# A change to a kernel

A Trainium2 kernel in raw Bass. Each change is traced through the code before it is run; then its result is given, and at the end why.

## The inputs

From the reference program:

~~~python
kernel_name = 'mk_perceiver_d1_seqx_r4_9c0083'
~~~

The reference program's inputs, by name, type and shape:

~~~text
x: float32 [2, 256, 256]
ctx_1024: float32 [2, 4096, 256]
L0_xattn_w_q: float32 [256, 1024]
L0_xattn_w_k: float32 [256, 1024]
L0_xattn_w_v: float32 [256, 1024]
L0_xattn_w_o: float32 [1024, 256]
L0_attn_Wq: float32 [256, 1024]
L0_attn_Wkv: float32 [256, 2048]
L0_attn_Wo: float32 [1024, 256]
L0_attn_pre_proj: float32 [16, 16]
L0_attn_post_proj: float32 [16, 16]
L0_attn_mem_k: float32 [16, 16, 64]
L0_attn_mem_v: float32 [16, 16, 64]
L0_ffn_w_gate: float32 [768, 256]
L0_ffn_w_up: float32 [768, 256]
L0_ffn_w_down: float32 [256, 768]
~~~

## The kernel

This version passes the check below. Parts that the changes do not touch are left out, as marked.

~~~python
from contextlib import ExitStack
import concourse.bass as bass
from concourse import mybir
F32 = mybir.dt.float32
F32R = mybir.dt.float32r
ALU = mybir.AluOpType
ACT = mybir.ActivationFunctionType
X = mybir.AxisListType.X
P = 128
BATCH, SEQ, D = 2, 256, 256
CTX = 4096
HEADS, DH = 16, 64
INNER = HEADS * DH
TOK_TILES = BATCH * SEQ // P
QT = SEQ // P
DC = D // P
PAIRS = HEADS // 2
SCALE = DH ** -0.5
EPS = 1e-5
class Resources:
    def __init__(self, nc, stack):
        self.nc, self.stack = nc, stack
    def sbuf(self, name, shape, dtype=F32):
        return self.stack.enter_context(self.nc.sbuf_tensor(name, shape, dtype))
    def psum(self, name, shape, dtype=F32):
        return self.stack.enter_context(self.nc.psum_tensor(name, shape, dtype))
    def sem(self, name):
        return self.stack.enter_context(self.nc.semaphore(name))
def wait_past(eng, sem, value):
    if not isinstance(value, int) or value > 0:
        eng.wait_ge(sem, value)
NORMALISED = 3 * TOK_TILES
# ... lines 33 to 46 left out
def invert_std(pool, moments, power, chain, inverse_std):
    pool.memset(power[:, :], -0.5).then_inc(inverse_std, 1)
    pool.wait_ge(chain, 2 * TOK_TILES)
    pool.tensor_scalar(moments[:, :, 1], moments[:, :, 1], EPS, None, ALU.add).then_inc(inverse_std, 1)
    pool.wait_ge(inverse_std, 2)
    pool.tensor_tensor(moments[:, :, 1], moments[:, :, 1], power[:, :], ALU.pow).then_inc(inverse_std, 1)
def cross_attention(nc, x, ctx_in, w_q, w_k, w_v, w_o, x_res, ident):
    CHUNK = 512
    STEPS = CTX // CHUNK
    KT = CHUNK // P
    LOAD = 4
    LOADS = CTX // P // LOAD
    HALF = CTX // P // 2
    PAIR = 2 * DH
    V_TILES = HALF // STEPS
    A, B = 0, 1
    with ExitStack() as stack:
# ... lines 64 to 99 left out
        SLOTS = 1 + len(more_rows)
# ... lines 101 to 128 left out
        max_chain = r.sem("max_chain")
        maxT_made = r.sem("maxT_made")
        max_ready = r.sem("max_ready")
        scores_made = r.sem("scores_made")
        exp_done = r.sem("exp_done")
        sum_done = r.sem("sum_done")
        fold_done = r.sem("fold_done")
        pv_done = r.sem("pv_done")
        den_made = r.sem("den_made")
        recip_done = r.sem("recip_done")
        outT_ready = r.sem("outT_ready")
        y_made = r.sem("y_made")
        y_added = r.sem("y_added")
        def v_before(b, i):
            return b * (PAIRS + 1) * STEPS + (0 if is_first(i) else (i + 1) * STEPS)
        def v_pieces(b, i, parity, j):
            for_next = not (isinstance(i, int) and i == PAIRS - 1)
            if is_first(i):
                return [(2 * j, parity, for_next), (2 * j + 1, 1 - parity, False)]
            return [(j, parity, for_next)]
        def v_bank(m):
            return (v_ps, out_ps)[m % 2]
        def slot_of(n):
            slots = [m % SLOTS if m < LOADS else 0 for m in range(n + 1)]
            return slots[n], slots[:n].count(slots[n])
        def rows_of(n):
            slot = slot_of(n)[0]
            return ctx_rows[:, :, :] if slot == 0 else more_rows[slot - 1]
        def load_before(n):
            return max(m for m in range(n) if slot_of(m)[0] == slot_of(n)[0])
        def pairs_of_batch(eng, b, body):
            body(b * PAIRS, b, 0, 0)
            with eng.Fori(0, PAIRS // 2 - 2) as k:
                for parity in (1, 0):
                    i = k * 2 + (2 - parity)
                    body(b * PAIRS + i, b, i, parity)
            for i in range(PAIRS - 3, PAIRS):
                body(b * PAIRS + i, b, i, i % 2)
        def context_banks(n):
            return [k_ps[c][:, :] if n >= LOADS else scores[n % 2][:, c, :] for c in range(DC)]
        def context_high(act, n):
            act.wait_ge(ctxT_made, n + 1)
            for c, bank in enumerate(context_banks(n)):
                act.activation(ctxT_hi[:, c, n % LOADS * CHUNK:(n % LOADS + 1) * CHUNK], bank, ACT.Copy
                               ).then_inc(ctx_high, 1)
        def context_low(dve, n):
            keys = slice(n % LOADS * CHUNK, (n % LOADS + 1) * CHUNK)
            for c, bank in enumerate(context_banks(n)):
                dve.wait_ge(ctx_high, DC * n + c + 1)
                dve.tensor_tensor(ctxT_lo[:, c, keys], bank, ctxT_hi[:, c, keys].bitcast(F32), ALU.subtract
                                  ).then_inc(ctx_low, 1)
        def next_group(b, i, j):
            last_pair = isinstance(i, int) and i == PAIRS - 1 and b < BATCH - 1
            return (b + 1) * LOADS + j - 1 if last_pair and j > 0 else None
        def is_first(it):
            return isinstance(it, int) and it == 0
        def stays_in_batch(i):
            return not (isinstance(i, int) and i == PAIRS - 1)
        def last_batch(b, i):
            return b - 1 if is_first(i) else b
        x_tiles = x.rearrange("b (t p) d -> p (b t) d", p=P)
        ctx_tiles = ctx_in.rearrange("b (p t) d -> b p t d", p=P)
        block = stack.enter_context(nc.Block())
        @block.sync
        def _(sp):
            def load_weights(i):
                widths = (PAIR, PAIR, PAIR if isinstance(i, int) and i == PAIRS - 1 else 2 * PAIR)
                for n, (w, width) in enumerate(zip((w_q, w_k, w_v), widths)):
                    sp.dma_start(w_raw[:, :, n * PAIR:n * PAIR + width],
                                 w[:, bass.ds(i * PAIR, width)].rearrange("(c p) n -> p c n", p=P)
                                 ).then_inc(w_loaded, 16)
            sp.dma_start(x_res[:, :, :], x_tiles).then_inc(x_loaded, 16)
            for b in range(BATCH):
                for n in range(b * LOADS, (b + 1) * LOADS):
                    slot, before = slot_of(n)
                    if before > 0:
                        sp.wait_ge(ctxT_made, load_before(n) + 1)
                    tiles = slice(n % LOADS * LOAD, (n % LOADS + 1) * LOAD)
                    sp.dma_start(rows_of(n), ctx_tiles[b, :, tiles, :]).then_inc(ctx_loaded[slot], 16)
                    if n == SLOTS - 1:
                        load_weights(0)
                def body(it, b, i, parity):
                    wait_past(sp, w_low, it)
                    wait_past(sp, wq_copied, it)
                    if not is_first(it):
                        load_weights(i)
                    wait_past(sp, y_made, it)
                    sp.dma_start(wo_pair[:, :], w_o[bass.ds(i * P, P), :]).then_inc(wo_loaded, 16)
                pairs_of_batch(sp, b, body)
        @block.gpsimd
        def _(pool):
            pool.memset(ident[:, :], 0.0).then_inc(ident_made, 1)
            pool.wait_ge(ident_made, 1)
            pool.affine_select(out=ident[:, :], in_=ident[:, :], compare_op=ALU.not_equal, fill=1.0, base=0,
                               pattern=[[-1, P]], channel_multiplier=1).then_inc(ident_made, 1)
            pool.memset(ones[:, :], 1.0).then_inc(consts_ready, 1)
            pool.memset(neg_max[:, :, :], 0.0).then_inc(consts_ready, 1)
            invert_std(pool, moments, power, norm_chain, inverse_std)
            pool.wait_ge(norm_chain, NORMALISED)
            pool.memset(k_ones[DH:P, A, :].bitcast(F32), 0.0).then_inc(consts_ready, 1)
            pool.wait_ge(consts_ready, 3)
            pool.memset(k_ones[0:DH, B, :].bitcast(F32), 0.0).then_inc(consts_ready, 1)
            pool.wait_ge(consts_ready, 4)
            pool.memset(k_ones[0:1, B, :].bitcast(F32), 1.0).then_inc(consts_ready, 1)
            def body(it, b, i, parity):
                pool.wait_ge(w_high, it + 1)
                pool.tensor_tensor(w_lo[:, :, :], w_raw[:, :, PAIR:], w_hi[:, :, :].bitcast(F32),
                                   ALU.subtract).then_inc(w_low, 1)
                pool.wait_ge(w_low, it + 1)
                for j in range(STEPS):
                    keys = slice(j * CHUNK, (j + 1) * CHUNK)
                    pool.wait_ge(k_staged, STEPS * it + j + 1)
                    pool.wait_ge(k_high, 2 * (STEPS * it + j) + 2)
                    staged = k_staged_rows[j % 2]
                    pool.tensor_tensor(k_split[DH:P, A, keys], staged[0:DH], k_split[0:DH, A, keys].bitcast(F32),
                                       ALU.subtract).then_inc(k_low, 1)
                    pool.tensor_tensor(k_split[0:DH, B, keys], staged[DH:P], k_split[DH:P, B, keys].bitcast(F32),
                                       ALU.subtract).then_inc(k_low, 1)
                pool.wait_ge(k_low, 2 * STEPS * (it + 1))
            pool.wait_ge(consts_ready, 5)
            for b in range(BATCH):
                pairs_of_batch(pool, b, body)
        @block.scalar
        def _(act):
            def split_weights(it, b, i):
                act.wait_ge(w_loaded, 48 * it + 48)
                wait_past(act, v_made, v_before(b, i))
                act.activation(w_hi[:, :, :], w_raw[:, :, PAIR:], ACT.Copy).then_inc(w_high, 1)
                act.activation(wq_pair[:, :, :], w_raw[:, :, 0:PAIR], ACT.Copy).then_inc(wq_copied, 1)
            def copy_v(b, i, parity, j):
                for m, half, for_next in v_pieces(b, i, parity, j):
                    act.wait_ge(v_made, v_before(b, i) + m + 1)
                    src = v_bank(m)[:, :].rearrange("p (t d) -> p t d", t=V_TILES)
                    tiles = slice(j * V_TILES, (j + 1) * V_TILES)
                    if for_next:
                        act.activation(v_far[:, parity, tiles, :], src[:, :, PAIR:2 * PAIR], ACT.Copy)
                    own = v_near[:, tiles, :] if half == parity else v_far[:, half, tiles, :]
                    act.activation(own, src[:, :, 0:PAIR], ACT.Copy).then_inc(v_copied, 1)
            def high_queries(it):
                act.wait_ge(q_made, it + 1)
                for h in (A, B):
                    for half in (0, DH):
                        act.activation(q_twice[half:half + DH, h, :], v_ps[h * DH:(h + 1) * DH, 0:SEQ],
                                       ACT.Copy).then_inc(q_high, 1)
            def high_keys(it, j):
                keys = slice(j * CHUNK, (j + 1) * CHUNK)
                act.wait_ge(k_made, STEPS * it + j + 1)
                ps = k_ps[j % 2]
                act.activation(k_split[0:DH, A, keys], ps[0:DH, :], ACT.Copy).then_inc(k_high, 1)
                act.activation(k_split[DH:P, B, keys], ps[DH:P, :], ACT.Copy).then_inc(k_high, 1)
            def stage_keys(it, j):
                if j >= 2:
                    act.wait_ge(k_low, 2 * (STEPS * it + j - 1))
                elif not is_first(it):
                    act.wait_ge(sum_done, 2 * STEPS * it - 2)
                    act.wait_ge(pv_done, STEPS * it - 1)
                act.activation(k_staged_rows[j % 2], k_ps[j % 2][:, :], ACT.Copy).then_inc(k_staged, 1)
            def body(it, b, i, parity):
                if is_first(i):
                    if b > 0:
                        split_weights(it, b, i)
                    high_queries(it)
                for j in range(STEPS + 1):
                    if j < STEPS:
                        keys = slice(j * CHUNK, (j + 1) * CHUNK)
                        if j > 0 or is_first(i):
                            high_keys(it, j)
                        stage_keys(it, j)
                    if j > 0:
                        keys = slice((j - 1) * CHUNK, j * CHUNK)
                        act.wait_ge(k_high, 2 * (STEPS * it + j))
                        act.activation(k_ones[0:DH, A, keys], k_split[0:DH, A, keys].bitcast(F32), ACT.Copy
                                       ).then_inc(k_copied, 1)
                        act.activation(k_ones[DH:P, B, keys], k_split[DH:P, B, keys].bitcast(F32), ACT.Copy
                                       ).then_inc(k_copied, 1)
                    if j > 3:
                        copy_v(b, i, parity, j - 4)
                copy_v(b, i, parity, STEPS - 3)
                copy_v(b, i, parity, STEPS - 2)
                act.wait_ge(maxT_made, it + 1)
                act.activation(q_low_max[DH:P, A, :], k_ps[0][DH:P, 0:SEQ], ACT.Copy).then_inc(max_ready, 1)
                for j in range(STEPS):
                    for h in (A, B):
                        n = 2 * (STEPS * it + j) + h
                        act.wait_ge(scores_made, n + 1)
                        if j == 0 and h == A:
                            act.wait_ge(k_low, 2 * STEPS * (it + 1))
                        if j >= 2 or not is_first(it):
                            act.wait_ge(sum_done, n - 3)
                            act.wait_ge(pv_done, STEPS * it + j - 1)
                        act.activation(probs[:, j % 2, h, :], flat_scores[h], ACT.Exp, scale=SCALE
                                       ).then_inc(exp_done, 1)
                    if j == 0:
                        copy_v(b, i, parity, STEPS - 1)
                    if j == 3 and stays_in_batch(i):
                        split_weights(it + 1, b, i + 1)
                    if next_group(b, i, j) is not None:
                        context_high(act, next_group(b, i, j))
                if stays_in_batch(i):
                    high_queries(it + 1)
                    high_keys(it + 1, 0)
                if next_group(b, i, STEPS) is not None:
                    context_high(act, next_group(b, i, STEPS))
            for b in range(BATCH):
                if b == 0:
                    for n in range(LOADS):
                        context_high(act, n)
                        if n == LOADS - 3:
                            split_weights(0, 0, 0)
                    act.wait_ge(consts_ready, 5)
                    act.activation(k_ones[DH:DH + 1, A, :], ones[DH:DH + 1, 0:1].to_broadcast([1, CTX]), ACT.Copy
                                   ).then_inc(ones_a, 1)
                pairs_of_batch(act, b, body)
        @block.vector
        def _(dve):
            dve.wait_ge(x_loaded, 16)
            normalise_rows(dve, x_res, xn, stats, moments, norm_chain, inverse_std)
            def divide(before):
                dve.wait_ge(den_made, before + 1)
                dve.reciprocal(recip, out_ps[:, 0:SEQ]).then_inc(recip_done, 1)
                dve.wait_ge(recip_done, before + 1)
                wait_past(dve, y_made, before)
                dve.tensor_tensor(outT[:, :], out_ps[:, SEQ:2 * SEQ], recip, ALU.mult).then_inc(outT_ready, 1)
            def add_output(before, b):
                dve.wait_ge(y_made, before + 1)
                dst = x_res[:, b * QT:(b + 1) * QT, :]
                dve.tensor_tensor(dst, dst, out_ps[:, :].rearrange("p (t d) -> p t d", t=QT), ALU.add
                                  ).then_inc(y_added, 1)
            def body(it, b, i, parity):
                def low_queries():
                    dve.wait_ge(q_high, 4 * it + 4)
                    dve.tensor_tensor(q_low_max[0:DH, A, :], v_ps[0:DH, 0:SEQ], q_twice[0:DH, A, :].bitcast(F32),
                                      ALU.subtract).then_inc(q_low, 1)
                    dve.tensor_tensor(q_low_max[DH:P, B, :], v_ps[DH:P, 0:SEQ], q_twice[DH:P, B, :].bitcast(F32),
                                      ALU.subtract).then_inc(q_low, 1)
                for j in range(STEPS + 1):
                    if j == 1 and not is_first(it):
                        divide(it - 1)
                    if j > 0:
                        for h in (A, B):
                            dve.wait_ge(pre_made, 2 * (STEPS * it + j - 1) + h + 1)
                            dve.tensor_reduce(step_max[:, :, 1 - h, j - 1], scores[h][:, :, :], X, ALU.max
                                              ).then_inc(max_done, 1)
                    if j == 2:
                        low_queries()
                    if j == 3 and not is_first(it):
                        add_output(it - 1, last_batch(b, i))
                dve.wait_ge(max_done, 2 * STEPS * (it + 1))
                dve.tensor_reduce(row_max[:, :, :], step_max[:, :, :, :], X, ALU.max).then_inc(max_chain, 1)
                dve.wait_ge(max_chain, 2 * it + 1)
                if is_first(it):
                    dve.wait_ge(consts_ready, 2)
                dve.tensor_scalar(neg_max[:, :, 0:P:DH], row_max[:, :, :], -1.0, None, ALU.mult
                                  ).then_inc(max_chain, 1)
                dve.wait_ge(maxT_made, it + 1)
                dve.tensor_copy(q_low_max[0:DH, B, :], k_ps[0][0:DH, 0:SEQ]).then_inc(max_ready, 1)
                for j in range(STEPS):
                    for h in (A, B):
                        n = 2 * (STEPS * it + j) + h
                        dve.wait_ge(exp_done, n + 1)
                        if j == 0:
                            dve.tensor_copy(prob_sum[:, h, :], probs[:, 0, h, :]).then_inc(sum_done, 1)
                        else:
                            dve.wait_ge(sum_done, n - 1)
                            dve.tensor_tensor(prob_sum[:, h, :], prob_sum[:, h, :], probs[:, j % 2, h, :], ALU.add
                                              ).then_inc(sum_done, 1)
                    if next_group(b, i, j) is not None:
                        context_low(dve, next_group(b, i, j))
                dve.wait_ge(sum_done, 2 * STEPS * (it + 1))
                half = KT * SEQ // 2
                dve.tensor_tensor(prob_sum[:, :, 0:half], prob_sum[:, :, 0:half], prob_sum[:, :, half:2 * half],
                                  ALU.add).then_inc(fold_done, 1)
                dve.wait_ge(fold_done, 2 * it + 1)
                dve.tensor_tensor(prob_sum[:, :, 0:SEQ], prob_sum[:, :, 0:SEQ], prob_sum[:, :, SEQ:2 * SEQ],
                                  ALU.add).then_inc(fold_done, 1)
                if next_group(b, i, STEPS) is not None:
                    context_low(dve, next_group(b, i, STEPS))
            for b in range(BATCH):
                for n in range(LOADS if b == 0 else 0):
                    context_low(dve, n)
                    if n == 3:
                        for c in range(DC):
                            dve.wait_ge(xT_made, c + 1)
                            dve.tensor_copy(xnT[:, c, :], k_ps[c][:, :]).then_inc(xT_copied, 1)
                pairs_of_batch(dve, b, body)
            divide(BATCH * PAIRS - 1)
            add_output(BATCH * PAIRS - 1, BATCH - 1)
        @block.tensor
        def _(pe):
            mm = pe.matmul
            pe.wait_ge(ident_made, 2)
            def transpose_context(n):
                slot, before = slot_of(n)
                pe.wait_ge(ctx_loaded[slot], 16 * (before + 1))
                if n >= LOADS:
                    pe.wait_ge(ctx_low, DC * n)
                elif n >= 2:
                    pe.wait_ge(ctx_low, DC * (n - 1))
                for t in range(LOAD):
                    for c in range(DC):
                        last = pe.transpose(context_banks(n)[c][:, t * P:(t + 1) * P],
                                            rows_of(n)[:, t, c * P:(c + 1) * P], ident[:, :])
                last.then_inc(ctxT_made, 1)
            def transpose_x():
                pe.wait_ge(norm_chain, NORMALISED)
                for c in range(DC):
                    for t in range(TOK_TILES):
                        last = pe.transpose(k_ps[c][:, t * P:(t + 1) * P], xn[:, t, c * P:(c + 1) * P], ident[:, :])
                    last.then_inc(xT_made, 1)
            def project_q(it, b):
                pe.wait_ge(wq_copied, it + 1)
                for c in range(DC):
                    last = mm(v_ps[:, 0:SEQ], wq_pair[:, c, :], xnT[:, c, b * SEQ:(b + 1) * SEQ],
                              start=(c == 0), stop=(c == DC - 1))
                last.then_inc(q_made, 1)
            def passes_of():
                return [(w, s, c) for w, s in ((w_hi, ctxT_lo), (w_lo, ctxT_hi), (w_hi, ctxT_hi)) for c in range(DC)]
            def project_k(it, j):
                passes = passes_of()
                for n, (w, s, c) in enumerate(passes):
                    last = mm(k_ps[j % 2][:, :], w[:, c, 0:PAIR], s[:, c, j * CHUNK:(j + 1) * CHUNK],
                              start=(n == 0), stop=(n == len(passes) - 1))
                last.then_inc(k_made, 1)
            def project_v(it, b, i, parity, j, tiles=None):
                passes = passes_of()
                pieces = v_pieces(b, i, parity, j)
                todo = [(piece, t) for piece in pieces for t in range(V_TILES)]
                if tiles is not None:
                    todo = todo[len(todo) // 2:] if tiles else todo[:len(todo) // 2]
                for (m, half, for_next), t in todo:
                    if t == 0 and m == 0:
                        pe.wait_ge(q_low, 2 * it + 2)
                    elif t == 0 and m == 1:
                        wait_past(pe, y_added, it)
                    elif t == 0:
                        pe.wait_ge(v_copied, v_before(b, i) + m - 1)
                    width = 2 * PAIR if for_next else PAIR
                    tile = half * HALF + j * V_TILES + t
                    for n, (w, s, c) in enumerate(passes):
                        last = mm(v_bank(m)[:, t * 2 * PAIR:t * 2 * PAIR + width], s[:, c, tile * P:(tile + 1) * P],
                                  w[:, c, PAIR:PAIR + width], start=(n == 0), stop=(n == len(passes) - 1))
                    if t == V_TILES - 1:
                        last.then_inc(v_made, 1)
            def scores_for_max(it, j):
                keys = slice(j * CHUNK, (j + 1) * CHUNK)
                for h in (A, B):
                    pe.wait_ge(k_low, 2 * (STEPS * it + j) + h + 1)
                    if j > 0:
                        pe.wait_ge(max_done, 2 * (STEPS * it + j - 1) + h + 1)
                    else:
                        wait_past(pe, exp_done, 2 * STEPS * it)
                    for qt in range(QT):
                        last = mm(scores[h][:, qt, :], q_twice[:, h, qt * P:(qt + 1) * P], k_split[:, h, keys],
                                  start=True, stop=True)
                    last.then_inc(pre_made, 1)
            def scores_by_keys(it, j, h):
                if j > 0:
                    pe.wait_ge(exp_done, 2 * (STEPS * it + j - 1) + h + 1)
                for t in range(KT):
                    keys = slice((j * KT + t) * P, (j * KT + t + 1) * P)
                    out = flat_scores[h][:, t * SEQ:(t + 1) * SEQ]
                    mm(out, k_split[:, h, keys], q_twice[:, h, :], start=True, stop=False)
                    last = mm(out, k_ones[:, h, keys], q_low_max[:, h, :], start=False, stop=True)
                last.then_inc(scores_made, 1)
            def product_with_v(it, b, i, parity, j):
                if j == 0:
                    pe.wait_ge(v_copied, v_before(b, i) + len(v_pieces(b, i, parity, 0)) * STEPS)
                pe.wait_ge(exp_done, 2 * (STEPS * it + j) + 2)
                for t in range(KT):
                    half, tile = (j * KT + t) // HALF, (j * KT + t) % HALF
                    v = v_near[:, tile, :] if half == parity else v_far[:, 1 - parity, tile, :]
                    for h in (A, B):
                        last = mm(out_ps[h * DH:(h + 1) * DH, SEQ:2 * SEQ], v[:, h * DH:(h + 1) * DH],
                                  probs[:, j % 2, h, t * SEQ:(t + 1) * SEQ],
                                  start=(j == 0 and t == 0), stop=(j == STEPS - 1 and t == KT - 1))
                last.then_inc(pv_done, 1)
            def sum_over_keys(it):
                pe.wait_ge(fold_done, 2 * it + 2)
                for h in (A, B):
                    last = mm(out_ps[h * DH:(h + 1) * DH, 0:SEQ], ones[:, :], prob_sum[:, h, 0:SEQ],
                              start=True, stop=True)
                last.then_inc(den_made, 1)
            def project_output(it):
                pe.wait_ge(outT_ready, it + 1)
                pe.wait_ge(wo_loaded, 16 * (it + 1))
                for qt in range(QT):
                    last = mm(out_ps[:, qt * D:(qt + 1) * D], outT[:, qt * P:(qt + 1) * P], wo_pair[:, :],
                              start=True, stop=True)
                last.then_inc(y_made, 1)
            def body(it, b, i, parity):
                if is_first(i):
                    project_q(it, b)
                for j in range(STEPS):
                    if j >= 2:
                        pe.wait_ge(k_staged, STEPS * it + j - 1)
                    if is_first(i):
                        pe.wait_ge(w_low, it + 1)
                        pe.wait_ge(ctx_low, DC * (j + 1 if b == 0 else (b + 1) * LOADS))
                    if j > 0 or is_first(i):
                        project_k(it, j)
                    if j == (0 if is_first(i) else 1) and not is_first(it):
                        sum_over_keys(it - 1)
                    if j == 2 and is_first(i):
                        pe.wait_ge(ctx_low, DC * (b + 1) * LOADS)
                    if j > 1:
                        if j == 2:
                            pe.wait_ge(q_high, 4 * it + 4)
                        scores_for_max(it, j - 2)
                    if j == 3 and not is_first(it):
                        project_output(it - 1)
                    if j > 3:
                        project_v(it, b, i, parity, j - 4)
                scores_for_max(it, STEPS - 2)
                project_v(it, b, i, parity, STEPS - 4)
                scores_for_max(it, STEPS - 1)
                project_v(it, b, i, parity, STEPS - 3)
                project_v(it, b, i, parity, STEPS - 2)
                if is_first(it):
                    pe.wait_ge(consts_ready, 5)
                    pe.wait_ge(ones_a, 1)
                pe.wait_ge(max_chain, 2 * it + 2)
                for qt in range(QT):
                    last = pe.transpose(k_ps[0][:, qt * P:(qt + 1) * P], neg_max[:, qt, :], ident[:, :])
                last.then_inc(maxT_made, 1)
                project_v(it, b, i, parity, STEPS - 1, tiles=0)
                pe.wait_ge(q_low, 2 * it + 2)
                pe.wait_ge(max_ready, 2 * it + 2)
                pe.wait_ge(k_copied, 2 * STEPS * (it + 1))
                for j in range(STEPS):
                    for h in (A, B):
                        scores_by_keys(it, j, h)
                    if j == 0:
                        project_v(it, b, i, parity, STEPS - 1, tiles=1)
                    if j > 0:
                        product_with_v(it, b, i, parity, j - 1)
                    if next_group(b, i, j) is not None:
                        transpose_context(next_group(b, i, j))
                if stays_in_batch(i):
                    project_q(it + 1, b)
                    pe.wait_ge(w_low, it + 2)
                    project_k(it + 1, 0)
                product_with_v(it, b, i, parity, STEPS - 1)
                if next_group(b, i, STEPS) is not None:
                    transpose_context(next_group(b, i, STEPS))
            for b in range(BATCH):
                for n in range(LOADS if b == 0 else 0):
                    transpose_context(n)
                    if n == 2:
                        transpose_x()
                if b == 0:
                    pe.wait_ge(xT_copied, DC)
                pairs_of_batch(pe, b, body)
            sum_over_keys(BATCH * PAIRS - 1)
            project_output(BATCH * PAIRS - 1)
MEM = 16
KEYS = MEM + SEQ
ROWS = P // HEADS
GPS = 2
STEP_ROWS = GPS * ROWS
SA_STEPS = SEQ // STEP_ROWS
RING = 3
LOW = -3.0e38
PADDED = MEM + SEQ
SECOND = P // STEP_ROWS - 1
TAIL = KEYS - 2 * P
TAIL_ROWS = 32
FF = 768
FC = FF // P
BLOCK = 32
NB = FF * D // P // BLOCK
W_MAX = 2.0 ** 3 - 1.0
ROUND = 1.5 * 2.0 ** 23
TINY = 1e-12
WT_BANKS = FF * D // P // 512
GATE, UP, DOWN = range(3)
W_OPS = 9
W_PARTS = 6
def load_ffn_weight(sp, dst, w, loaded):
    sp.dma_start(dst.rearrange("p (t i) -> p t i", t=w.shape[0] // P),
                 w.rearrange("(t p) i -> p t i", p=P)).then_inc(loaded, 16)
def quantise_weight(dve, part, w, scales, chain, done):
    blocks = [P, NB, BLOCK]
    w = w.rearrange("p (b k) -> p b k", k=BLOCK)
    top, bottom, scale, inverse = (scales[:, n, :] for n in range(4))
    if part == 0:
        dve.tensor_reduce(top, w, X, ALU.max).then_inc(chain, 1)
    elif part == 1:
        dve.tensor_reduce(bottom, w, X, ALU.min).then_inc(chain, 1)
    elif part == 2:
        dve.wait_ge(chain, done + 2)
        dve.scalar_tensor_tensor(top, bottom, -1.0, top, ALU.mult, ALU.max).then_inc(chain, 1)
        dve.wait_ge(chain, done + 3)
        dve.tensor_scalar(scale, top, 1.0 / W_MAX, TINY, ALU.mult, ALU.max).then_inc(chain, 1)
        dve.wait_ge(chain, done + 4)
        dve.reciprocal(inverse, scale).then_inc(chain, 1)
    elif part == 3:
        dve.wait_ge(chain, done + 5)
        dve.tensor_tensor(w, w, inverse.unsqueeze(2).to_broadcast(blocks), ALU.mult).then_inc(chain, 1)
    elif part == 4:
        dve.wait_ge(chain, done + 6)
        dve.tensor_scalar(w, w, ROUND, ROUND, ALU.add, ALU.subtract).then_inc(chain, 1)
        dve.wait_ge(chain, done + 7)
        dve.tensor_scalar(w, w, W_MAX, -W_MAX - 1.0, ALU.min, ALU.max).then_inc(chain, 1)
    else:
        dve.wait_ge(chain, done + 8)
        dve.tensor_tensor(w, w, scale.unsqueeze(2).to_broadcast(blocks), ALU.mult).then_inc(chain, 1)
def transpose_weight(pe, w, row_tiles, k, out, ident):
    width = FF * D // P // row_tiles
    c, t = k // row_tiles, k % row_tiles
    return pe.transpose(out, w[:, t * width + c * P:t * width + (c + 1) * P], ident[:, :])
def self_attention(nc, w_q, w_kv, w_o, pre_proj, post_proj, mem_k, mem_v, w_gate, w_up, w_down, ffn_wT,
                   x_res, ident):
    with ExitStack() as stack:
        r = Resources(nc, stack)
        LATE = SEQ - SECOND * STEP_ROWS
        shared = r.sbuf("shared", [P, HEADS * (SEQ + LATE)])
        wq_sb = shared[:, 0:DC * INNER].rearrange("p (c n) -> p c n", c=DC)
        wkv_sb = shared[:, DC * INNER:3 * DC * INNER].rearrange("p (c n) -> p c n", c=DC)
        mixed = [shared[:, 0:HEADS * SEQ].rearrange("p (k i) -> p k i", k=HEADS),
                 shared[:, HEADS * SEQ:].rearrange("p (k i) -> p k i", k=HEADS)]
        wide = r.sbuf("wide", [P, 3 * FF * D // P])
        hidden_w = [wide[:, n * FF * D // P:(n + 1) * FF * D // P] for n in (GATE, UP, DOWN)]
        mixed_tail = r.sbuf("mixed_tail", [BATCH * TAIL_ROWS, HEADS, STEP_ROWS])
        w_scales = r.sbuf("w_scales", [P, 4, NB])
        wo_sb = r.sbuf("wo_sb", [P, PAIRS, D])
        normed = r.sbuf("normed", [P, PAIRS * SEQ])
        xn = normed[:, 0:TOK_TILES * D].rearrange("p (t d) -> p t d", t=TOK_TILES)
        xnT = r.sbuf("xnT2", [P, DC, BATCH * PADDED + TAIL_ROWS - TAIL])
        xnT_tokens = xnT[:, :, 0:BATCH * PADDED].rearrange("p c (b n) -> p c b n", b=BATCH)[:, :, :, MEM:PADDED]
        outT = normed[:, :].rearrange("p (k i) -> p k i", k=PAIRS)
        stats = r.sbuf("stats2", [P, TOK_TILES, 6])
        moments = r.sbuf("moments2", [P, TOK_TILES, 2])
        power = r.sbuf("power2", [P, TOK_TILES])
        q_sb = r.sbuf("q_sb", [P, PAIRS, BATCH * SEQ])
        kT = r.sbuf("kT", [P, PAIRS, BATCH, KEYS])
        v_sb = r.sbuf("v_sb", [P, TOK_TILES, INNER])
        v_tail = r.sbuf("v_tail", [BATCH * TAIL_ROWS, INNER])
        memk_sb = r.sbuf("memk_sb", [P, 2, DH])
        dots_sb = r.sbuf("dots_sb", [P, HEADS, KEYS])
        grouped = r.sbuf("grouped", [P, 2, P // ROWS, KEYS])
        expd = r.sbuf("expd", [P, RING, GPS, KEYS])
        proj_sb = r.sbuf("proj_sb", [HEADS, 2, HEADS])
        spread = r.sbuf("spread", [HEADS, P])
        same_row = r.sbuf("same_row", [P, ROWS])
        rep = r.sbuf("rep", [P, 2, HEADS])
        kron = r.sbuf("kron", [P, 2, HEADS, ROWS])
        kron_scaled = r.sbuf("kron_scaled", [P, RING, GPS, P])
        row_of = r.sbuf("row_of", [P, 1])
        columns = r.sbuf("columns", [P, GPS, STEP_ROWS])
        weighted = r.sbuf("weighted", [P, ROWS])
        causal = r.sbuf("causal", [P, GPS, STEP_ROWS])
        top = r.sbuf("top", [P, RING, GPS])
        neg_top = r.sbuf("neg_top", [P, RING, GPS])
        total = r.sbuf("total", [P, RING, GPS])
        inv_total = r.sbuf("inv_total", [P, RING, GPS])
        bank = [r.psum(f"bank{n}", [P, 2, 512]) for n in range(4)]
        wq_in = r.sem("wq_in")
        wkv_in = r.sem("wkv_in")
        wo_in = r.sem("wo_in")
        hidden_in = r.sem("hidden_in")
        hidden_chain = r.sem("hidden_chain")
        hidden_made = r.sem("hidden_made2")
        hidden_copied = r.sem("hidden_copied2")
        small_in = r.sem("small_in")
        norm_chain = r.sem("norm_chain2")
        inverse_std = r.sem("inverse_std2")
        xT_made = r.sem("xT_made2")
        xT_copied = r.sem("xT_copied2")
        consts = r.sem("consts")
        padded = r.sem("padded")
        memv_in = r.sem("memv_in")
        kron_made = r.sem("kron_made")
        kron_chain = r.sem("kron_chain")
        memk_made = r.sem("memk_made")
        memk_copied = r.sem("memk_copied")
        proj_made = r.sem("proj_made")
        proj_copied = [r.sem("proj_by_act"), r.sem("proj_by_dve")]
        dots_made = r.sem("dots_made")
        dots_copied = [r.sem("dots_by_act"), r.sem("dots_by_dve")]
        regrouped = [[r.sem(f"regrouped_{eng}{pair}") for pair in range(PAIRS)] for eng in ("sp", "pool")]
        mix_made = r.sem("mix_made")
        masked = r.sem("masked")
        top_done = r.sem("top_done")
        neg_done = r.sem("neg_done")
        exp_done = r.sem("exp_done2")
        tail_zero = r.sem("tail_zero")
        inv_done = r.sem("inv_done")
        kron_done = r.sem("kron_done")
        post_made = r.sem("post_made")
        mixed_by_act = r.sem("mixed_by_act")
        mixed_by_dve = r.sem("mixed_by_dve")
# ... lines 720 to 723 left out
        Q, K, V = range(3)
        projections = [(kind, n) for n in range(PAIRS) for kind in (Q, K)] + [(V, n) for n in range(2 * TOK_TILES + 2)]
        NPROJ = len(projections)
        NQK = 2 * PAIRS
        def mix_places(n, at, end):
            ring = [bank[2][:, 0, :], bank[2][:, 1, :], bank[3][:, 0, :]][n % RING]
            if end <= 512 // GPS:
                return [ring.rearrange("p (g c) -> p g c", g=GPS)[:, :, at:end]]
            return [ring[:, at:end].unsqueeze(1), bank[3][:, 1, at:end].unsqueeze(1)]
        def mix_group(n, g, keys):
            places = mix_places(n, 0, keys)
            return places[0][:, g, :] if len(places) == 1 else places[g][:, 0, :]
        def places_until(n):
            return n + n // SA_STEPS
        def projection_bank(n):
            return bank[2 + n % 4 // 2][:, n % 2, :]
        def hidden_bank(n):
            return bank[2 + n // 2 % 2][:, n % 2, :]
        def down_bank(n):
            return bank[n % WT_BANKS // 2][:, n % WT_BANKS % 2, :]
        def dot_keys(t):
            return MEM + (t + 1) * P
        def step_keys(s):
            return MEM + (s + 1) * STEP_ROWS
        def regroup(eng, b, t, half):
            if b > 0:
                eng.wait_ge(mix_made, (b - 1) * SA_STEPS + (t + 1) * SA_STEPS // QT)
            for h in range(half, HEADS, 2):
                n = (b * QT + t) * PAIRS + h // 2
                eng.wait_ge(dots_copied[n % 2], n // 2 + 1)
                keys = dot_keys(t)
                eng.dma_start(grouped[h * ROWS:(h + 1) * ROWS, t, :, 0:keys], dots_sb[:, h, 0:keys]
                              ).then_inc(regrouped[h % 2][h // 2], 16)
# ... lines 757 to 817 left out
        def copy_dots(eng, scaled_copy, n):
            t = n // PAIRS % QT
            pair = n % PAIRS
            keys = dot_keys(t)
            eng.wait_ge(dots_made, n + 1)
            if n >= PAIRS:
                for half in range(2):
                    eng.wait_ge(regrouped[half][pair], 16 * (n // PAIRS))
            scaled_copy(dots_sb[:, 2 * pair:2 * pair + 2, 0:keys], bank[n % 2][:, :, 0:keys]
                        ).then_inc(dots_copied[n % 2], 1)
        def mixed_place(n, to, skipped=0):
            i = n % SA_STEPS * STEP_ROWS - skipped
            return to[:, :, i:i + STEP_ROWS].rearrange("p k (g r) -> p g k r", g=GPS)
        def late_steps(n):
            return n // SA_STEPS * (SA_STEPS - SECOND) + max(0, n % SA_STEPS - SECOND)
        def mixed_source(n, rows, half, at):
            return bank[n % 2][0:rows, half, at:at + GPS * P].rearrange("p (g k r) -> p g k r", g=GPS, k=HEADS)
        @block.scalar
        def _(act):
            def copy(out, src):
                return act.activation(out, src, ACT.Copy)
            def scaled_copy(out, src):
                return act.activation(out, src, ACT.Copy, scale=SCALE)
            def copy_projections(first, end):
                for n in range(first, end, 2):
                    act.wait_ge(proj_made, n + 1)
                    copy_projection(copy, n)
            def exponentials(n):
                keys = step_keys(n % SA_STEPS)
                act.wait_ge(neg_done, n + 1)
                if n >= RING:
                    act.wait_ge(post_made, n - RING + 1)
                    act.wait_ge(inv_done, n - RING + 1)
                for g in range(GPS):
                    act.activation(expd[:, n % RING, g, 0:keys], mix_group(n, g, keys), ACT.Exp,
                                   bias=neg_top[:, n % RING, g:g + 1], accum_out=total[:, n % RING, g:g + 1]
                                   ).then_inc(exp_done, 1)
            def copy_mixed(n):
                act.wait_ge(post_made, n + 1)
                copy(mixed_place(n, mixed[0]), mixed_source(n, P, 0, 0)).then_inc(mixed_by_act, 1)
            def copy_scores(b, t):
                for n in range((b * QT + t) * PAIRS, (b * QT + t + 1) * PAIRS, 2):
                    copy_dots(act, scaled_copy, n)
            for m in range(PAIRS):
                copy_projections(2 * m, 2 * m + 2)
                if m > 0 and (m - 1) % 2 == 0:
                    copy_dots(act, scaled_copy, m - 1)
            if (PAIRS - 1) % 2 == 0:
# ... lines 866 to 871 left out
            def copy_weight(n, src):
                act.wait_ge(hidden_made, n + 1)
                copy(ffn_wT[:, n // WT_BANKS, n % WT_BANKS * 512:(n % WT_BANKS + 1) * 512], src
                     ).then_inc(hidden_copied, 1)
# ... lines 876 to 896 left out
        def _(dve):
# ... lines 898 to 926 left out
            def copy_projections(first, end):
                for n in range(first + 1, end, 2):
                    dve.wait_ge(proj_made, n + 1)
                    copy_projection(dve.tensor_copy, n)
                    m, part = n // 2 // W_PARTS, n // 2 % W_PARTS
                    if m > UP:
                        continue
                    if m > 0 and part == 0:
                        dve.wait_ge(hidden_chain, m * W_OPS)
                    quantise_weight(dve, part, hidden_w[m], w_scales, hidden_chain, m * W_OPS)
            def scaled_copy(out, src):
                return dve.tensor_scalar(out, src, SCALE, None, ALU.mult)
# ... lines 939 to 952 left out
            def invert(n):
                dve.wait_ge(exp_done, GPS * (n + 1))
                dve.reciprocal(inv_total[:, n % RING, :], total[:, n % RING, :]).then_inc(inv_done, 1)
                dve.wait_ge(inv_done, n + 1)
                if n >= RING:
                    dve.wait_ge(post_made, n - RING + 1)
                for g in range(GPS):
                    dve.tensor_scalar(kron_scaled[:, n % RING, g, :], kron[:, 1, :, :], inv_total[:, n % RING, g:g + 1],
                                      None, ALU.mult).then_inc(kron_done, 1)
            def copy_mixed(n):
                if n % SA_STEPS < SECOND:
                    return
                dve.wait_ge(post_made, n + 1)
                if n % SA_STEPS == SA_STEPS - 1:
                    rows = slice(n // SA_STEPS * TAIL_ROWS, n // SA_STEPS * TAIL_ROWS + TAIL)
                    dve.tensor_copy(mixed_tail[rows, :, :].rearrange("p k (g r) -> p g k r", g=GPS),
                                    mixed_source(n, TAIL, 1, GPS * P))
                ins = dve.tensor_copy(mixed_place(n, mixed[1], SECOND * STEP_ROWS), mixed_source(n, P, 1, 0))
                ins.then_inc(mixed_by_dve, 1)
            def copy_scores(b, t):
                for n in range((b * QT + t) * PAIRS + 1, (b * QT + t + 1) * PAIRS, 2):
                    copy_dots(dve, scaled_copy, n)
            for m in range(PAIRS):
                copy_projections(2 * m, 2 * m + 2)
                if m > 0 and (m - 1) % 2 == 1:
                    copy_dots(dve, scaled_copy, m - 1)
            if (PAIRS - 1) % 2 == 1:
# ... lines 980 to 1009 left out
        def _(pe):
# ... lines 1011 to 1018 left out
            def small_constants():
                pe.wait_ge(small_in, 16 * (2 + PAIRS))
                pe.wait_ge(consts, 3 + GPS * STEP_ROWS)
                mm(bank[1][:, 0, 0:2 * HEADS], spread[:, :], proj_sb[:, :, :].rearrange("p a k -> p (a k)"),
                   start=True, stop=True).then_inc(kron_made, 1)
                pe.transpose(bank[1][:, 1, 0:P], memk_sb[:, :, :].rearrange("p a d -> p (a d)"), ident[:, :]
                             ).then_inc(memk_made, 1)
            def project(n):
# ... lines 1027 to 1034 left out
                for c in range(DC):
# ... lines 1036 to 1039 left out
                    else:
# ... lines 1041 to 1045 left out
                        else:
                            w = [xnT[:, c, b * PADDED + QT * P:b * PADDED + QT * P + TAIL_ROWS] for b in range(BATCH)]
                    if kind == V and m >= 2 * TOK_TILES:
                        for b in range(BATCH):
                            last = mm(projection_bank(n)[b * TAIL_ROWS:(b + 1) * TAIL_ROWS], w[b], a,
# ... lines 1051 to 1054 left out
            def dots(n):
                t, b, pair = n // PAIRS % QT, n // PAIRS // QT, n % PAIRS
                keys = dot_keys(t)
                if n >= 2:
                    pe.wait_ge(dots_copied[n % 2], (n - 2) // 2 + 1)
                for half in range(2):
                    tokens = (b * QT + t) * P
                    rows = slice(half * DH, (half + 1) * DH)
                    last = mm(bank[n % 2][:, half, 0:keys], q_sb[rows, pair, tokens:tokens + P],
                              kT[rows, pair, b, 0:keys], start=True, stop=True)
                last.then_inc(dots_made, 1)
# ... lines 1066 to 1110 left out
            def output(n):
                for pair in range(PAIRS):
                    last = mm(bank[2 + n % 2][:, 1, 0:D], outT[:, pair, n % QT * P:(n % QT + 1) * P], wo_sb[:, pair, :],
                              start=(pair == 0), stop=(pair == PAIRS - 1))
                last.then_inc(y_made, 1)
            def all_dots(b, t):
                for n in range((b * QT + t) * PAIRS, (b * QT + t + 1) * PAIRS):
                    dots(n)
            def dots_of_pair(m):
                for eng in range(2):
                    pe.wait_ge(proj_copied[eng], m + 1)
                dots(m)
# ... lines 1123 to 1135 left out
            for m in (GATE, UP):
                pe.wait_ge(hidden_chain, (m + 1) * W_OPS)
                for k in range(4 * WT_BANKS):
                    at = m * WT_BANKS + k // 4
                    if k % 4 == 0 and at >= 4:
                        pe.wait_ge(hidden_copied, at - 3)
                    last = transpose_weight(pe, hidden_w[m], FC, k, hidden_bank(at)[:, k % 4 * P:(k % 4 + 1) * P], ident)
# ... lines 1143 to 1146 left out
            for b in range(BATCH):
# ... lines 1148 to 1158 left out
                for n in range(first, first + SA_STEPS + RING - 1):
                    if n < first + SA_STEPS:
                        mix(n)
                    if n == first + RING - 1 and b > 0:
                        pe.wait_ge(hidden_copied, 3 * WT_BANKS)
                    if n >= first + RING - 1:
# ... lines 1165 to 1177 left out
def gated_ffn(nc, ffn_wT, x_res, out, ident):
    A_MAX = 2.0 ** 15 - 1.0
    U_STEPS = 65536.0
    N = BATCH * SEQ
    TOP, BOTH, SCL, INV, PRE = FC, FC + 1, FC + 2, FC + 3, FC + 4
    with ExitStack() as stack:
# ... lines 1184 to 1226 left out
        INPUT, GATES, UPS, GATED, PRODUCT = range(5)
        CHUNKS = [1, FC, FC, FC, FC]
        BEFORE = [sum(CHUNKS[:n]) for n in range(6)]
        SCALES = [2, 2, 2, 3, 3]
        SCALED = [sum(SCALES[:n + 1]) for n in range(5)]
        thirds = [slice(k * FC // 3, (k + 1) * FC // 3) for k in range(3)]
        tokens = [slice(t * P, (t + 1) * P) for t in range(TOK_TILES)]
        def hidden_bank(n):
            return bank[n % 6]
        def scale_of(which):
            return limits[:, which, SCL:SCL + 1]
        def inverse_of(which):
            return limits[:, which, INV:INV + 1]
        block = stack.enter_context(nc.Block())
        @block.sync
        def _(sp):
            for t in range(TOK_TILES):
                sp.wait_ge(y_added, t + 1)
                sp.dma_start(out.rearrange("b (t p) d -> p (b t) d", p=P)[:, t, :], x_res[:, t, :]).then_inc(stored, 16)
            sp.wait_ge(stored, 16 * TOK_TILES)
        @block.gpsimd
        def _(pool):
            invert_std(pool, moments, power, norm_chain, inverse_std)
            pool.memset(moves[:, 0:1], ROUND).then_inc(moves_set, 1)
            pool.memset(moves[:, 1:2], -ROUND).then_inc(moves_set, 1)
            for n in range(5):
                pool.wait_ge(top_found, n + 1)
                pool.partition_all_reduce(limits[:, n, BOTH:BOTH + 1], limits[:, n, TOP:TOP + 1], P,
                                          bass.bass_isa.ReduceOp.max).then_inc(peak, 1)
        @block.scalar
        def _(act):
            def move(which, t, src):
                return act.activation(t, src, ACT.Identity, bias=moves[:, 0:1], scale=inverse_of(which))
            def copy_hidden(n, place):
                act.wait_ge(hidden_made, n + 1)
                act.activation(place, hidden_bank(n)[:, :], ACT.Copy).then_inc(hidden_copied, 1)
# ... lines 1263 to 1294 left out
            def move(which, t, src):
                return dve.tensor_scalar(t, src, inverse_of(which), ROUND, ALU.mult, ALU.add)
            def hold(t):
                return dve.tensor_scalar(t, t, ROUND + A_MAX, ROUND - A_MAX - 1.0, ALU.min, ALU.max)
            def back(which, t):
                return dve.tensor_scalar(t, t, ROUND, scale_of(which), ALU.subtract, ALU.mult)
            def largest(which, c, src):
                dve.tensor_reduce(limits[:, which, c:c + 1], src, X, ALU.max, apply_absolute_value=True
                                  ).then_inc(peak_read, 1)
            def find_top(which):
                a = limits[:, which, :]
                dve.wait_ge(peak_read, BEFORE[which + 1])
                dve.tensor_reduce(a[:, TOP:TOP + 1], a[:, 0:CHUNKS[which]], X, ALU.max).then_inc(top_found, 1)
            def find_scale(which, unit=1.0, pre=None):
                a = limits[:, which, :]
                done = SCALED[which] - SCALES[which]
                dve.wait_ge(peak, which + 1)
                dve.tensor_scalar(a[:, SCL:SCL + 1], a[:, BOTH:BOTH + 1], 1.0 / A_MAX if pre is None else pre,
                                  TINY * unit, ALU.mult, ALU.max).then_inc(scaled, 1)
                dve.wait_ge(scaled, done + 1)
                dve.reciprocal(a[:, INV:INV + 1], a[:, SCL:SCL + 1]).then_inc(scaled, 1)
                dve.wait_ge(scaled, done + 2)
# ... lines 1317 to 1441 left out
def perceiver_layer(nc, x, ctx_1024, x_w_q, x_w_k, x_w_v, x_w_o, a_w_q, a_w_kv, a_w_o, pre_proj, post_proj,
                    mem_k, mem_v, w_gate, w_up, w_down, out):
    with ExitStack() as stack:
        r = Resources(nc, stack)
        ident = r.sbuf("ident", [P, P])
        x_res = r.sbuf("x_res", [P, TOK_TILES, D])
        cross_attention(nc, x, ctx_1024, x_w_q, x_w_k, x_w_v, x_w_o, x_res, ident)
        ffn_wT = r.sbuf("ffn_wT", [P, 3, FF * D // P])
        self_attention(nc, a_w_q, a_w_kv, a_w_o, pre_proj, post_proj, mem_k, mem_v, w_gate, w_up, w_down, ffn_wT,
                       x_res, ident)
        gated_ffn(nc, ffn_wT, x_res, out, ident)
_INS = ['x', 'ctx_1024', 'L0_xattn_w_q', 'L0_xattn_w_k', 'L0_xattn_w_v', 'L0_xattn_w_o', 'L0_attn_Wq',
        'L0_attn_Wkv', 'L0_attn_Wo', 'L0_attn_pre_proj', 'L0_attn_post_proj', 'L0_attn_mem_k', 'L0_attn_mem_v',
        'L0_ffn_w_gate', 'L0_ffn_w_up', 'L0_ffn_w_down']
_OUTS = [((2, 256, 256), 'float32')]
def kernel(**inputs):
# ... lines 1458 to 1463 left out
    for name in _INS:
        a = _np.ascontiguousarray(inputs[name])
        arrays[f"in_{name}_dram"] = a
        args.append(nc.dram_tensor(f"in_{name}_dram", a.shape, _mybir.dt.from_np(a.dtype), kind="ExternalInput").ap())
    for i, (shape, dtype) in enumerate(_OUTS):
        dt = _mybir.dt.from_np(_np.dtype(dtype))
        args.append(nc.dram_tensor(f"out_{i}_dram", shape, dt, kind="ExternalOutput").ap())
# ... lines 1471 to 1475 left out
~~~

## The check

Each version is built for the chip and then run in the instruction-level simulator with its race detector on. The run must end, and the outputs must be finite and agree with the reference within bounds. A version can fail by a data race, a semaphore race, a deadlock, NaN or inf, wrong values, a read of memory that it has not written, or a refusal by the build. The simulator fills memory that was never written with NaN and refuses most reads of bytes that still belong to an earlier tile.

## Change 1, to the kernel above

~~~diff
--- before.py
+++ after.py
@@ -301,9 +301,8 @@
                                        ).then_inc(k_copied, 1)
                         act.activation(k_ones[DH:P, B, keys], k_split[DH:P, B, keys].bitcast(F32), ACT.Copy
                                        ).then_inc(k_copied, 1)
-                    if j > 3:
-                        copy_v(b, i, parity, j - 4)
-                copy_v(b, i, parity, STEPS - 3)
+                    if j > 2:
+                        copy_v(b, i, parity, j - 3)
                 copy_v(b, i, parity, STEPS - 2)
                 act.wait_ge(maxT_made, it + 1)
                 act.activation(q_low_max[DH:P, A, :], k_ps[0][DH:P, 0:SEQ], ACT.Copy).then_inc(max_ready, 1)
@@ -371,7 +370,7 @@
                                               ).then_inc(max_done, 1)
                     if j == 2:
                         low_queries()
-                    if j == 3 and not is_first(it):
+                    if j == 2 and not is_first(it):
                         add_output(it - 1, last_batch(b, i))
                 dve.wait_ge(max_done, 2 * STEPS * (it + 1))
                 dve.tensor_reduce(row_max[:, :, :], step_max[:, :, :, :], X, ALU.max).then_inc(max_chain, 1)
@@ -536,12 +535,11 @@
                         scores_for_max(it, j - 2)
                     if j == 3 and not is_first(it):
                         project_output(it - 1)
-                    if j > 3:
-                        project_v(it, b, i, parity, j - 4)
+                    if j > 2:
+                        project_v(it, b, i, parity, j - 3)
                 scores_for_max(it, STEPS - 2)
-                project_v(it, b, i, parity, STEPS - 4)
+                project_v(it, b, i, parity, STEPS - 3)
                 scores_for_max(it, STEPS - 1)
-                project_v(it, b, i, parity, STEPS - 3)
                 project_v(it, b, i, parity, STEPS - 2)
                 if is_first(it):
                     pe.wait_ge(consts_ready, 5)
~~~

### Trace

1. Hunks in order. (a) ACT: `copy_v` in the staging loop becomes `if j > 2: copy_v(..., j - 3)` and the separate `copy_v(STEPS - 3)` goes. Buffers: `v_near`, `v_far`, banks `v_ps`/`out_ps`; semaphores `v_made`, `v_copied`. (b) DVE: `add_output(it - 1)` moves from j == 3 to j == 2; `out_ps`, `x_res`, `y_made`, `y_added`. (c) PE: `project_v(j - 3)` for j > 2, then 5 and 6 among the last two `scores_for_max`.

2. Coverage, STEPS = 8. PE: j = 3..7 gives pieces 0..4, then 5, 6, and 7 in two halves. ACT: `range(STEPS + 1)` gives j = 3..8, so 0..5, then 6, then 7 inside the exp loop. Each index occurs once on both engines, in ascending order. Totals stay 16 for a first pair and 8 for the others, so `v_before(1, 0)` = 72 = 16 + 7*8 holds.

3. Can PE at j = 3 reach project_v(0)? Piece m = 0 waits `q_low >= 2*it + 2`. DVE issues `low_queries()` at its j = 2, after reducing step 1, whose `pre_made` comes from `scores_for_max(it, 1)` at PE j = 3, ahead of project_v(0). `q_high` comes from `high_queries`, before the ACT loop or in the previous body. The wait is met, and q in `v_ps` has been read by both engines before it is overwritten.

4. First pair of batch 1, it = 8: project_v(0) also has m = 1, with `wait_past(pe, y_added, 8)`. Would DVE be stuck behind step 2's scores, which PE issues only at j = 4? The moved `add_output(7)` runs at DVE j = 2, needing only step 1's scores and `y_made >= 8`. PE runs `project_output(7)` at j = 3 before project_v(0); it needs `outT_ready` 8 from `divide(7)` at DVE j = 1, fed by `sum_over_keys(7)` at PE j = 0. The chain is acyclic; hunk (b) is what makes it so. At it = 0 the wait vanishes and `out_ps` has no prior user.

5. Ordinary pair, it = 3: project_v(0) uses only `v_ps`. m = 1 falls at PE j = 4 and waits `y_added >= 3`, signalled at DVE j = 2. PE's `scores_for_max(it, 2)` waits on step 1's `max_done`, incremented before the add. No circle; `out_ps` is not written while the add reads it.

6. ACT against PE. At ACT j = 3, `high_keys` needs `k_made` for step 3, posted before project_v(0); `stage_keys` waits `k_low >= 2*(8*it + 2)`, which Pool supplies from ACT steps 0 and 1. Then copy_v(0) waits on PE j = 3. PE j = 4 needs `k_staged` 8*it + 3 (ACT j = 2) and, in a first pair, m = 2 and m = 3 need `v_copied` base + 1 and base + 2, both from copy_v(0). PE j = 5 needs `k_staged` base + 4, staged at ACT j = 3 before its copy. Mid trip j = 5 repeats this shift.

7. Tail. ACT j = 8 runs copy_v(5), awaiting project_v(5), which follows `scores_for_max(it, 6)`; that needs Pool's step 6, staged at ACT j = 6. Step 7 keys were staged at ACT j = 7. In a first pair project_v(6) has m = 12, 13 needing base + 11 and base + 12, covered by copy_v(5). `maxT_made` is awaited by ACT only after copy_v(6), whose matmuls precede the transpose. Sound.

8. Are the inputs of the earlier matmuls ready? A first pair reads context tiles 0, 1 and 16, 17 at j = 3; `pe.wait_ge(ctx_low, DC * (b + 1) * LOADS)` stands at j = 2. `w_lo` was awaited before the projections.

9. Do earlier copies overwrite V still in use? The last `product_with_v` of pair it-1 is before body(it) on PE, and the Trainium skill's TensorE page says matmuls start and complete in program order, so `v_made` for piece 0 implies those reads are over. Bank reuse keeps `v_copied >= v_before + m - 1`, covering piece m - 2 in the same bank.

10. `add_output` earlier: `x_res` columns still follow `last_batch(b, i)`, and successive adds stay a pair apart. Buffer declarations are left out, so aliasing of `v_near` is not visible; batch 1 context loads touch only `ctx_rows`.

11. Weighing: no fault was found. The riskiest access is m = 1 writing `out_ps` at PE j = 3 of it = 8, closed by `wait_past(pe, y_added, it)` with the add at DVE j = 2. The version should pass.

Verdict before the run: it passes the check (chance of passing: 93 in 100).

### Result

The version passed the check. It also gave the right result on a Trainium2 chip.

## Why change 1 passed

A near version deadlocked:

~~~text
DeadlockException: Deadlock detected!
simulate(): machine quiescent with 53 timeline(s) still parked — deadlock:
  core 0 I-13815: parked on SemWait { wait: SyncWait { sync_type: semaphore, id: 144, ant_name: Some("y_made"), wait_mode: sem_ge_reg, wait_value: None, wait_reg: Some("SP_tmp_162") }, receive_overhead_ns: 0 }
  core 0 I-2260: parked on SemWait { wait: SyncWait { sync_type: semaphore, id: 129, ant_name: Some("v_made"), wait_mode: sem_ge_imm, wait_value: Some(74), wait_reg: None }, receive_overhead_ns: 8 }
[cut]
~~~

From that version to this one:

~~~diff
--- before.py
+++ after.py
@@ -371,5 +371,5 @@
                     if j == 2:
                         low_queries()
-                    if j == 3 and not is_first(it):
+                    if j == 2 and not is_first(it):
                         add_output(it - 1, last_batch(b, i))
                 dve.wait_ge(max_done, 2 * STEPS * (it + 1))
~~~

The weak point is the first pair of batch 1 (it = 8). There `v_pieces` gives two pieces per step, so PE's `project_v(8, ..., 0)`, now issued at j = 3, includes m = 1. That piece writes `out_ps` and waits `wait_past(pe, y_added, it)`, that is `y_added` >= 8. The add that posts it must not need anything PE issues later.

With `if j == 2 and not is_first(it): add_output(it - 1, ...)`, the last scores that DVE needs before the add are step 1's (`pre_made` from `scores_for_max(it, 1)`), and the add itself waits `y_made` >= 8 from `project_output(7)`. PE issues both at j = 3, before `project_v(0)`.

The near version adds at DVE j = 3, after reducing step 2. Those scores come from `scores_for_max(it, 2)` at PE j = 4, behind the waiting `project_v(0)`: a circle.

The message fits. `v_before(1, 0)` = 1 * 9 * 8 = 72, and ACT's wait for m = 1 is 72 + 1 + 1 = 74, the parked `v_made` value. The parked `y_made` register wait is likely SP in the following pair. PE's own parked wait is not in the printed part.

Ordinary pairs put m = 1 at PE j = 4, after `scores_for_max(it, 2)`, so they would not close this circle. The deciding rule, in-order issue with waits, is read from the code and the message.

The trace in hindsight. The forecast was right, and step 4 decided it: it named it = 8, m = 1, `y_added` >= 8 and the need for hunk (b), which is exactly what the near version lacks. Recounted: base 72 for batch 1, `k_staged` 8*it + 3 at PE j = 4, and `v_copied` base + 12 after copy_v(5) all agree with the code. Step 10 rested partly on left-out buffer declarations. The pass shows no aliasing fault that the simulator detects, and the chip run gave the right result. Step 4's remark that `out_ps` has no prior user at it = 0 also leans on unprinted lines.

To carry over. When a matmul that waits on another engine's result is moved one step earlier in PE's order, list what that engine must finish before it posts the result, and check that PE issues all of it before the wait. Do this separately for first-of-batch iterations that carry extra pieces.
